# A change to a kernel

A Trainium2 kernel in raw Bass. Each change is traced through the code before it is run; then its result is given, and at the end why.

## The inputs

The reference program's inputs, by name, type and shape:

~~~text
L0_attn_Z_in: float32 [4, 256, 256]
L0_attn_A_l: float32 [32, 32]
L0_attn_r_l: float32 [1]
L0_attn_B_l: float32 [32, 32]
L0_attn_C_l: float32 [32, 32]
L0_ffn_rn_pre1: float32 [256]
L0_ffn_rn_pre2: float32 [256]
L0_ffn_rn_post1: float32 [256]
L0_ffn_rn_post2: float32 [256]
L0_ffn_rn_post: float32 [256]
L0_ffn_w_gate: float32 [256, 1024]
L0_ffn_w_up: float32 [256, 1024]
L0_ffn_w_down: float32 [1024, 256]
L0_ffn_router_w: float32 [256, 8]
L0_ffn_router_scale: float32 [256]
L0_ffn_per_expert_scale: float32 [8]
L0_ffn_we_gate: float32 [8, 256, 128]
L0_ffn_we_up: float32 [8, 256, 128]
L0_ffn_we_down: float32 [8, 128, 256]
L1_attn_w_dkv: float32 [128, 256]
L1_attn_w_q: float32 [256, 256]
L1_attn_w_uk: float32 [256, 128]
L1_attn_w_uv: float32 [256, 128]
L1_attn_w_o: float32 [256, 256]
L1_ffn_wg: float32 [256, 8]
L1_ffn_w1: float32 [8, 128, 256]
L1_ffn_w2: float32 [8, 256, 128]
~~~

## The kernel

This version passes the check below. Parts that the changes do not touch are left out, as marked.

~~~python
from collections import namedtuple
from contextlib import ExitStack
import concourse.bass as bass
from concourse import mybir
F32 = mybir.dt.float32
F32R = mybir.dt.float32r
U32 = mybir.dt.uint32
ALU = mybir.AluOpType
ACT = mybir.ActivationFunctionType
AX = mybir.AxisListType
P = 128
D = 256
TOKENS = 1024
TILES = TOKENS // P
BT = 4
BLK = BT * P
# ... lines 17 to 20 left out
U1 = E
# ... lines 22 to 26 left out
HD = D // HEADS
SLOT = 32
SEQ = 256
LAG = 2
# ... lines 31 to 41 left out
WA = 2 * D + 2 * P + D + D + 2 * D
W_Q, W_C, W_K, W_V, W_O = 0, 2 * D, 3 * D, 4 * D, 5 * D
PAIRS = HEADS // 2
PAIR = 2 * HD
K_ROWS = 3 * PAIR
# ... lines 47 to 52 left out
LN_STEPS = (57, 61)
Z_STEP = 66
HALF = PAIRS // 2
SLOTS = 16
STACKED = 16 * 9
HALVES = SLOTS // HALF
Stage = namedtuple("Stage", "s kind p gap k before after d0 d1")
FAR = 3.0e38
NA = 3
N_SETUP = 6
def program(nc, x_in, w0, w1, wr, pre, posts, att0, r0, ident_in, cap_in, iota_in, wa, rows_in, bias_in, split_out, z_rows, y_rows,
            out,
            stages=STAGES):
    with ExitStack() as ctx:
# ... lines 67 to 70 left out
        ps = ctx.enter_context(nc.psum_tensor("ps", [P, 8, 512], F32))
# ... lines 72 to 90 left out
        gel = sb("gel", [P, 2, BLK])
        act32 = sb("act32", [P, 2, BLK])
# ... lines 93 to 158 left out
        ch = sb("ch", [P, BLK], F32R)
        cl = sb("cl", [P, BLK], F32R)
        qh = sb("qh", [P, 2, BLK], F32R)
        ql = sb("ql", [P, 2, BLK], F32R)
        kh, kl = ah, al
        qs = sb("qs", [P, SLOTS, SEQ], F32R)
# ... lines 165 to 174 left out
        pad = sb("pad", [P, 2 * SEQ], F32R)
# ... lines 176 to 195 left out
        z_s = sem("z_ready")
# ... lines 197 to 207 left out
        ah1_s = sem("hidden1_hi_ready")
        al1_s = sem("hidden1_lo_ready")
        down1_s = sem("down1_ready")
# ... lines 211 to 217 left out
        msq_s = sem("moe_squares")
# ... lines 219 to 262 left out
        written_s = [[sem(f"{kind}_written{m}") for m in range(2)] for kind in "qk"]
        rows_s = sem("k_rows_rounded")
        pad_zero_s = sem("zeros_ready")
        pad_s = sem("k_rows_spread")
        stack_s = [sem(f"stacks_loaded{i}") for i in range(HALVES)]
# ... lines 268 to 306 left out
        for i, (s, kind) in enumerate(chain):
            p = NORMS.index((s, 0))
            plan.append(Stage(s, kind, p, NORMS.index((s, 1)) - p, blocks[kind],
                              chain[i - 1][1] if i else None, chain[i + 1][1] if i + 1 < len(chain) else None,
                              blocks["ffn0"], blocks["ffn1"]))
# ... lines 312 to 314 left out
        for st in plan:
# ... lines 316 to 359 left out
        def units(st, b, kind):
            return {"ffn0": U0, "ffn1": U1}[kind] * ({"ffn0": st.d0, "ffn1": st.d1}[kind] + b * (st.kind == kind))
        def before(st, b):
            return st.kind if b else st.before
        def first_later(n):
            return f0 and n < U1
        def up_bank(n):
# ... lines 367 to 375 stand in the diff
            if not f0 or n < 2:
                return 6 - 2 * (n % 2)
            return 2 if n == 2 else 4 + 2 * (n % 2)
        attn1_p = [st.p for st in plan if st.kind == "attn1"][0]
        blocks_before_attn1 = [st.d1 for st in plan if st.kind == "attn1"][0] if "attn1" in stages else 0
        def prepare_at(st, b):
            return 5 if b == 0 and st.before != "ffn0" else 4
        last_ffn0 = max(st.s for st in plan if st.kind == "ffn0")
        WL = 4
# ... lines 385 to 397 left out
        def pair_scores(gp):
            bank = ps[:, gp % 2, :]
            return bank[:, 0:SEQ], bank[:, SEQ:2 * SEQ], ps[:, MISC_BANK, 0:SEQ]
# ... lines 401 to 405 left out
        def _(sp):
            def load_x(b):
                parts = 1 if b else 2
                for i in range(parts):
                    lo, hi = BT * b + BT * i // parts, BT * b + BT * (i + 1) // parts
                    sp.dma_start(x[:, lo:hi, :], x_in[P * lo:P * hi, :].rearrange("(t p) d -> p t d", p=P))\
                      .then_inc(x_in_s[2 * i + b], 16)
            def store(lo, hi):
                sp.dma_start(out[P * lo:P * hi, :].rearrange("(t p) d -> p t d", p=P), x[:, lo:hi, :]).then_inc(out_s, 16)
            def write(b, m, kind):
                hi, lo, hi_s, lo_s = ((qh, ql, qh_s, ql_s), (kh, kl, kh_s, kl_s))[kind]
                sp.wait_ge(hi_s, 2 * b + m + 1)
                sp.wait_ge(lo_s, 2 * b + m + 1)
                for i, src in enumerate((hi, lo)):
                    sp.dma_start(split_out[kind, i, b, P * m:P * (m + 1), :], src[:, m, :].bitcast(F32))\
                      .then_inc(written_s[kind][m], 16)
            def read(h):
                n, m, i = h // 2, h % 2, h % HALVES
                b, cols, rows = n // 2, slice(n % 2 * SEQ, (n % 2 + 1) * SEQ), slice(P * m, P * (m + 1))
# ... lines 425 to 435 stand in the diff
                    for e in range(2):
                        r = PAIR * part + HD * e
                        sp.dma_start(ks[r:r + HD, slots, e, :].bitcast(F32), src[e]).then_inc(stack_s[i], 16)
            def load_weights(u):
                if u >= NST:
                    sp.wait_ge(w_lo, u - NST + 1)
                src, n = (w0[u], 3 * D) if u < U0 else (w1[u - U0], 2 * D)
                sp.dma_start(stage[:, u % NST, 0:n], src).then_inc(stage_s[u % NST], 16)
            def load_rows(n):
                q = pair_no(n)
                if n % U0 >= DENSE + Z_RING:
                    sp.wait_ge(ztp_ps, q - Z_RING + 1)
                sp.dma_start(z_slot(n), slot_rows(z_rows, n)).then_inc(zrow_s[q % Z_RING], 16)
            def store_rows(n):
                sp.wait_ge(y_s, pair_no(n) + 1)
                sp.dma_start(slot_rows(y_rows, n), y_slot(n)).then_inc(yrow_s[n % 2], 16)
# ... lines 452 to 456 left out
            sp.wait_ge(setup_rt, 1)
            sp.dma_start(z_rows.rearrange("(t p) d -> p t d", p=P),
                         tmp[:, 0:1, :].broadcast_to([P, SLOT_TILES, D])).then_inc(zero_in_s, 16)
            for fb in range(1, f0):
                later = [later_weights(fb, v) for v in range(DENSE)]
                later = [U0 + c for c in later if c is not None]
                if later:
                    sp.wait_ge(ztp_ps, PAIRS0 * (fb - 1))
                for u in later:
                    load_weights(u)
                sp.wait_ge(w_lo, later[-1] + 1 if later else U0)
                sp.wait_ge(scat_s, 16 * BT * TOP0 * fb)
                for i in range(Z_RING):
                    load_rows(U0 * fb + DENSE + i)
                for v in range(DENSE, LAST + 2):
                    if v + Z_RING < LAST:
                        load_rows(U0 * fb + v + Z_RING)
                    if v == LAST - 1 and fb == f0 - 1:
                        sp.wait_ge(ztp_ps, PAIRS0 * fb)
# ... lines 476 to 479 left out
            if "attn1" in stages:
                for b in range(2):
                    sp.wait_ge(x_s[b], last_ffn0 + 1)
                sp.dma_start(wa_raw, wa).then_inc(wa_s, 16)
                sp.dma_start(bias[:, :], bias_in).then_inc(sel_in_s, 16)
                sp.dma_start(rows_raw, rows_in).then_inc(sel_in_s, 16)
                sp.wait_ge(pad_zero_s, 1)
                for part in range(3):
                    for e in range(2):
                        r = PAIR * part + HD * (1 - e)
                        sp.dma_start(ks[r:r + HD, :, e, :].bitcast(F32),
                                     pad[0:HD, 0:SEQ].bitcast(F32).rearrange("p (o q) -> p o q", o=1)
                                     .broadcast_to([HD, SLOTS, SEQ])).then_inc(zero_s, 16)
                sp.wait_ge(rows_s, 1)
                sp.dma_start(ks[K_ROWS:P, :, :, :].rearrange("p s e q -> p s (e q)").bitcast(F32),
                             pad[K_ROWS:P, :].bitcast(F32).rearrange("p (o q) -> p o q", o=1)
                             .broadcast_to([P - K_ROWS, SLOTS, 2 * SEQ])).then_inc(pad_s, 16)
                sp.wait_ge(zero_s, 6 * 16)
# ... lines 498 to 505 left out
            sp.wait_ge(x_s[0], len(stages))
            store(0, BT)
            sp.wait_ge(x_half_s, 1)
            store(BT, BT + 2)
            sp.wait_ge(x_s[1], len(stages))
            store(BT + 2, TILES)
            sp.wait_ge(out_s, 48)
        @block.gpsimd
        def _(pool):
# ... lines 515 to 523 left out
            def ln_scale(p):
# ... lines 525 to 536 left out
                if p:
                    pool.wait_ge(z_s, p)
# ... lines 539 to 555 left out
            def hidden_lo(st, b):
                after_ffn0 = before(st, b) == "ffn0"
                if after_ffn0:
                    moe_rms(f0 - 1)
                    sum_rms(f0 - 1)
                for c in range(U1):
                    n = U1 * (st.k + b) + c
                    hi, lo = hidden_parts(n)
                    if after_ffn0 and c < NA:
# ... lines 565 to 581 stand in the diff
                        cols = slice(i * WA // WL, (i + 1) * WA // WL)
                        if i == 0:
                            pool.wait_ge(wah_s, 1)
                        nc.gpsimd.tensor_tensor(wa_l[:, cols], wa_raw[:, cols], wa_h[:, cols].bitcast(F32),
                                                ALU.subtract).then_inc(wal_s, 1)
# ... lines 587 to 601 left out
            def gather(fb, t):
# ... lines 603 to 607 left out
                for r, rows in ((0, macc), (1, tmp)):
                    nc.gpsimd.indirect_dma_start(
                        rows[:, t, :], None, y_rows,
# ... lines 611 to 624 left out
            for st in plan:
                for b in range(2):
                    if st.kind == "ffn1":
                        if before(st, b) == "ffn0":
                            gather_all(f0 - 1)
                        hidden_lo(st, b)
                    elif st.kind == "ffn0":
# ... lines 632 to 645 left out
                    elif b == 0:
                        ln_scale(st.p + 1)
                        for hd in range(4 * HEADS):
                            if hd == LN_STEPS[0] - TURN + 1:
                                ln_scale(st.p + 2)
                            mask(hd)
                if st.kind == "ffn1" and st.k == 0 and "attn1" in stages:
# ... lines 653 to 660 left out
        def _(pe):
# ... lines 662 to 665 left out
            def transposes(p):
                pe.wait_ge(z_s, p + 1)
# ... lines 668 to 686 left out
            def logits(bank, n):
                pe.wait_ge(lgt_s, n + 1)
                for t in range(BT):
                    mm = pe.transpose(ps[:, bank, t * E:(t + 1) * E], lgt[:, t * P:(t + 1) * P], ident[0:E, 0:E])
# ... lines 691 to 697 stand in the diff
            def block_start(st, b):
                if before(st, b) == "ffn0":
                    pe.wait_ge(prod_s, units(st, b, "ffn0") - 1)
                if before(st, b) == "ffn1":
                    pe.wait_ge(ah1_s, units(st, b, "ffn1"))
# ... lines 703 to 708 left out
            def routed_start(st, b):
                n = units(st, b, "ffn0")
                which, bank = (0, 2) if st.kind == "ffn0" else (1, 3)
                down0(n - LAG)
# ... lines 713 to 733 left out
            def dense_block(st, b):
                for c in range(U0):
# ... lines 736 to 749 left out
                    if c >= LAG:
                        down0(c - LAG)
# ... lines 752 to 871 left out
            def down0(n):
# ... lines 873 to 891 left out
                for t in range(BT):
                    o = ps[:, base + t // 2, (t % 2) * D:(t % 2 + 1) * D]
                    start = (c == 0 and t % 2 == 0) if c < J0 else True
                    mm = split3(o, ah[:, n % NA, t * P:(t + 1) * P], al[:, n % NA, t * P:(t + 1) * P],
                                w0d_h[:, c, :], w0d_l[:, c, :], start, c >= J0 - 1, skip_group_check=c < J0)
                mm.then_inc(down_s, 1)
            def ffn1(st):
                k = st.k
                for b in range(2):
                    for c in range(U1):
                        n, fb = U1 * (k + b) + c, k + b
                        last_out = before(st, b) == "attn1"
                        if c == 0:
# ... lines 905 to 909 left out
                            if fb:
                                pe.wait_ge(tk, TK * routed["ffn1", fb - 1] + 1)
                            if after_first(st, b):
                                pe.wait_ge(acc_s, E + NA)
# ... lines 914 to 924 left out
                        if first_later(n) and n >= 5:
                            pe.wait_ge(ah1_s, n - 1)
                        elif n >= 3:
                            pe.wait_ge(ah1_s, n - 2)
                        for kc in range(KC):
                            mm = split3(ps[:, up_bank(n), :], w1_h[:, c, kc * P:(kc + 1) * P], w1_l[:, c, kc * P:(kc + 1) * P],
                                        zh[:, kc, :], zl[:, kc, :], kc == 0, kc == KC - 1)
                        mm.then_inc(h1_s, 1)
                        if c == 1 and not first_later(n):
                            logits(3, routed["ffn1", fb])
# ... lines 935 to 944 stand in the diff
                pe.wait_ge(al1_s, n + 1)
                if f0 and NA <= n < NA + 2:
                    pe.wait_ge(acc_s, E + n - 2)
                elif n >= (NA if f0 else 2):
                    pe.wait_ge(acc_s, E + n - 1)
                if n == 1:
                    pe.wait_ge(dn_s, f0)
                if n == 2 and f0:
                    pe.wait_ge(tk, TK * routed["ffn1", 0] + 1)
                if "attn1" in stages and n == U1 * 2:
                    pe.wait_ge(yt_s, 8)
                for t in range(BT):
# ... lines 957 to 963 stand in the diff
                pe.wait_ge(wal_s, WL)
                split_ready(p)
# ... lines 966 to 969 left out
                pe.wait_ge(acc_s, E + U1 * st.d1 - 1)
# ... lines 971 to 1002 left out
                if st.after != "ffn1":
# ... lines 1004 to 1045 left out
            def scores(hd):
# ... lines 1047 to 1049 left out
                if e == 0:
                    if gp % HALF == 0:
                        h = gp // HALF
                        pe.wait_ge(stack_s[h % HALVES], STACKED * (h // HALVES + 1))
                    if gp == 0:
                        for done in (kh_s, kl_s):
                            pe.wait_ge(done, 2)
                        pe.wait_ge(acc_s, E + U1 * blocks_before_attn1)
# ... lines 1058 to 1062 left out
                pe.matmul(second[e], qs[0:K_ROWS, slot, P:SEQ], k_both[:, e, :], start=True, stop=True).then_inc(s_ps, 1)
            def shift_turn(g):
                if g == 0:
# ... lines 1066 to 1068 left out
                    pe.wait_ge(acc_s, E + U1 * blocks_before_attn1)
# ... lines 1070 to 1136 left out
            def attn0_mt(a, i):
                z = z2[:, a, :, :]
                if i == 0:
                    pe.wait_ge(z_s, NORMS.index((1, a)) + 1)
# ... lines 1141 to 1170 left out
            for st in plan:
                {"ffn0": ffn0, "ffn1": ffn1, "attn1": attn1}[st.kind](st)
            last = st._replace(before=st.kind, d0=f0, d1=blocks["ffn1"])
            left_downs(last, 0)
        @block.scalar
        def _(act):
            def weights_hi(u):
                act.wait_ge(stage_s[u % NST], 16 * (u // NST + 1))
                raw = stage[:, u % NST, :]
                if u < U0:
                    if u == 0:
                        act.wait_ge(pre_s, 16)
                    for kc in range(KC):
                        nc.scalar.activation(w0u_h[:, u, kc, :, :], raw[:, kc * D:(kc + 1) * D], ACT.Copy,
                                             scale=pre_c[:, int(u >= J0), kc:kc + 1])
# ... lines 1186 to 1199 stand in the diff
                    nc.scalar.activation(zh[:, kc, :], ps[:, kc, :], ACT.Copy).then_inc(zh_s, 1)
            def squares(i, src, wait, before, done, tiles=range(BT)):
                if before[1]:
                    act.wait_ge(*before)
                for t in tiles:
                    act.wait_ge(*wait(t))
                    a = nc.scalar.activation(sq[:, t, :], src(t), ACT.Square, accum_out=ssq[:, i, t:t + 1])
                if BT - 1 in tiles:
# ... lines 1208 to 1214 left out
            def gelu(n):
# ... lines 1216 to 1218 left out
                if pair(n):
                    m = len(pair_tiles(n))
                    nc.scalar.activation(gel[:, n % 2, 0:m * P].rearrange("p (t h) -> p t h", t=m),
                                         ps[:, 1, 0:m * D].rearrange("p (t g h) -> p t g h", t=m, g=2)[:, :, 0, :],
                                         ACT.Gelu_apprx_tanh).then_inc(gelu_s, 1)
                else:
                    nc.scalar.activation(gel[:, n % 2, :], ps[:, 2 * (n % 2), :], ACT.Gelu_apprx_tanh).then_inc(gelu_s, 1)
            def act_hi(n):
                if pair(n):
                    act.wait_ge(at_ps, pair_no(n) + 1)
                    w = P * len(pair_tiles(n))
                    dst, src = ah[:, n % NA, 0:w], ps[:, 2, (n % 2) * D:(n % 2) * D + w]
                else:
                    act.wait_ge(prod_s, n + 1)
                    dst, src = ah[:, n % NA, :], act32[:, n % 2, :]
                if n >= NA:
                    act.wait_ge(down_s, n - NA + 1)
# ... lines 1236 to 1250 left out
            def scale_first(fb, t):
                act.wait_ge(gath_s[t], 16 * TOP0 * fb)
                act.wait_ge(gate_s, fb)
                nc.scalar.activation(macc[:, t, :], macc[:, t, :], ACT.Copy, scale=gate_w[:, fb % 2, t, 0:1])\
                  .then_inc(scaled_s, 1)
# ... lines 1256 to 1258 left out
            def moe_squares(fb, tiles=range(BT)):
                squares(1, lambda t: macc[:, t, :], lambda t: (mc_s, BT * (fb - 1) + t + 1) if fb else (acc_s, E),
                        (dsq_s, fb + 1), msq_s, tiles)
# ... lines 1262 to 1285 left out
            def routed_block(st, b):
                fb = st.k + b
                a, host = hosted(fb), HOST
                for v in range(U0):
# ... lines 1290 to 1308 left out
                    elif v:
# ... lines 1310 to 1325 left out
                    if v == (2 if fb == 1 else 4):
                        moe_squares(fb - 1)
                    if v == 2 and fb > 1:
                        for t in range(BT):
                            scale_first(fb - 1, t)
                    if v == FIN - 1:
                        sum_squares(fb - 1)
# ... lines 1333 to 1367 stand in the diff
                    if before(st, b) == "ffn0":
                        first_block(st)
                        continue
                    for c in range(U1):
                        n, fb = U1 * (k + b) + c, k + b
                        if c == 0:
# ... lines 1374 to 1379 left out
                            logits_t_out(routed["ffn1", fb], 3)
                        if c == 0 and before(st, b) == "attn1":
                            act.wait_ge(ob_ps, 8)
                        hidden(n)
                        if c == 2:
                            exps(routed["ffn1", fb])
                        if c == prepare_at(st, b) + 1 and p + b + 1 < norms:
                            normalise(p + b + 1)
# ... lines 1388 to 1390 left out
                        if fb == 1 and c == 4 and "attn1" in stages:
                            act.wait_ge(sel_in_s, 32)
                            nc.scalar.activation(pad[K_ROWS:P, :], rows_raw, ACT.Copy).then_inc(rows_s, 1)
            def q_hi(b, m):
                act.wait_ge(q_ps, 2 * b + m + 1)
                if b:
                    act.wait_ge(written_s[0][m], 32)
                nc.scalar.activation(qh[:, m, :], ps[:, q_bank(b, m), :], ACT.Copy, scale=-(HD ** -0.5)).then_inc(qh_s, 1)
            def c_hi(b):
                act.wait_ge(c_ps, b + 1)
                nc.scalar.activation(ch[:, :], ps[:, c_bank(b), :], ACT.Copy).then_inc(ch_s, 1)
            def k_hi(b, m):
                act.wait_ge(k_ps, 2 * b + m + 1)
                if b:
                    act.wait_ge(written_s[1][m], 32)
                nc.scalar.activation(kh[:, m, :], ps[:, k_bank(b, m), :], ACT.Copy).then_inc(kh_s, 1)
            def v_out(n):
                act.wait_ge(v_ps, n + 1)
                act.wait_ge(wal_s, WL + 2)
                if n >= 2:
                    act.wait_ge(pv_ps, 4 * (n - 1))
# ... lines 1412 to 1417 stand in the diff
                c_hi(0)
                q_hi(0, 0)
                q_hi(0, 1)
                k_hi(0, 0)
# ... lines 1422 to 1427 stand in the diff
                q_hi(1, 0)
                k_hi(1, 0)
                q_hi(1, 1)
                k_hi(1, 1)
                for s in range(4 * HEADS + SUM):
# ... lines 1433 to 1435 left out
                                out_hi(n, t)
                    if s % GROUP == 1 and GROUP < s < 4 * HEADS + GROUP:
# ... lines 1438 to 1445 stand in the diff
                        v_out(2 + V_STEPS.index(s - 1))
                    if s == Z_STEP + 1 and st.after:
                        z_hi(p + 2)
                if st.after != "ffn1":
                    out_hi(3, 0)
                    out_hi(3, 1)
            def shift_out(g):
# ... lines 1453 to 1456 left out
                nc.scalar.activation(qs[K_ROWS:P, slot:slot + 2, :],
# ... lines 1458 to 1464 left out
            def out_t(g):
# ... lines 1466 to 1468 left out
                nc.scalar.activation(ot[g // 4 % 2][:, g % 4, :], ps[:, PV_BANK, g % 2 * SEQ:(g % 2 + 1) * SEQ], ACT.Copy).then_inc(ot_s, 1)
# ... lines 1470 to 1476 left out
            def attn0_relu(a, i):
                act.wait_ge(sc_ps_s, 2 * a + i + 1)
                nc.scalar.activation(att[:, i, :, :], ps[:, 6 + i, :], ACT.Relu).then_inc(att_s, 1)
# ... lines 1480 to 1489 left out
            for st in plan:
                {"ffn0": ffn0, "ffn1": ffn1, "attn1": attn1}[st.kind](st)
        @block.vector
        def _(dve):
# ... lines 1494 to 1496 left out
            def weights_lo(u):
                dve.wait_ge(w_hi, u + 1)
                raw = stage[:, u % NST, :]
                if u < U0:
# ... lines 1501 to 1505 left out
                    V.tensor_tensor(w0d_l[:, u, :], raw[:, 2 * D:3 * D], w0d_h[:, u, :].bitcast(F32),
                                    ALU.subtract).then_inc(w_lo, 1)
                else:
                    V.tensor_tensor(w1_l[:, u - U0, :], raw[:, 0:2 * D], w1_h[:, u - U0, :].bitcast(F32),
                                    ALU.subtract).then_inc(w_lo, 1)
            def router_weights():
# ... lines 1512 to 1520 left out
                V.tensor_tensor(wr_l[:, :, :, 0:E], wr_raw[:, :, :, :], wr_h[:, :, :, 0:E].bitcast(F32),
                                ALU.subtract).then_inc(wr_split, 1)
            def ln_stats(p):
# ... lines 1524 to 1534 left out
                if p:
                    dve.wait_ge(z_s, p)
# ... lines 1537 to 1539 left out
            def normalise(p):
                b = NORMS[p][1]
                dve.wait_ge(zs_s, p + 1)
                if p >= 2:
                    last = last_norm(p)
                    if stages[NORMS[last][0]] == "attn0":
                        dve.wait_ge(sc_ps_s, 2 * b + 2)
                        dve.wait_ge(xz_s, b + 1)
                    else:
                        dve.wait_ge(zt_s, KC * zt_count(last))
                for t in range(BT):
                    i = V.tensor_scalar(z2[:, b, t, :], x[:, BT * b + t, :], mv[:, t, 0:1], zs[:, t:t + 1],
                                        ALU.subtract, ALU.mult)
                i.then_inc(z_s, 1)
            def z_lo(p):
                for kc in range(KC):
                    dve.wait_ge(zh_s, KC * (zt_count(p) - 1) + kc + 1)
                    V.tensor_tensor(zl[:, kc, :], ps[:, kc, :], zh[:, kc, :].bitcast(F32), ALU.subtract).then_inc(zl_s, 1)
# ... lines 1558 to 1565 left out
            def shift_logits(n, top):
# ... lines 1567 to 1571 left out
                V.tensor_tensor(lsh[:, :, :], lg[:, :, :], mx[:, :, 0:1].broadcast_to([P, BT, E]),
                                ALU.subtract).then_inc(lsh_s, 1)
# ... lines 1574 to 1585 left out
            def expert_weights(n, kind, slot):
                dve.wait_ge(lex_s, n + 1)
                tdone()
                tstep(V.tensor_tensor(em[:, :, :], lex[:, :, :], selm[:, :, :], ALU.mult))
                tdone()
                tstep(V.tensor_reduce(esum[:, :], em[:, :, :], AX.X, ALU.add))
                tdone()
                tstep(V.reciprocal(erec[:, :], esum[:, :]))
                tdone()
                tstep(V.tensor_tensor(gs[:, :, :], em[:, :, :], erec[:, :].rearrange("p (t o) -> p t o", o=1)
                                      .broadcast_to([P, BT, E]), ALU.mult))
                tdone()
                if kind == "ffn0":
                    pes = post_b[:, 3 * D:3 * D + E].rearrange("p (o e) -> p o e", o=1).broadcast_to([P, BT, E])
                    tstep(V.tensor_tensor(aff[:, slot, :, :], gs[:, :, :], pes, ALU.mult))
                else:
                    V.tensor_scalar(gs1[:, :, :], gs[:, :, :], 1.0, None, ALU.add).then_inc(step, 1)
                    steps["f1"] = steps.get("f1", 0) + 1
                    dve.wait_ge(step, 1 + KC + 2 * steps["f1"] - 1)
                    V.tensor_tensor(gs1[:, :, :], gs1[:, :, :], gs[:, :, :], ALU.subtract).then_inc(step, 1)
                    dve.wait_ge(step, 1 + KC + 2 * steps["f1"])
                    tstep(V.scalar_tensor_tensor(aff[:, slot, :, :], gs1[:, :, :], 0.5, selm[:, :, :], ALU.mult, ALU.mult))
                assert steps["tk"] == TK * (n + 1)
# ... lines 1609 to 1642 left out
            def act_lo(n):
                dve.wait_ge(ah_s, n + 1)
                if n >= NA:
                    dve.wait_ge(down_s, n - NA + 1)
                if pair(n):
                    w = P * len(pair_tiles(n))
                    dst, src, hi = al[:, n % NA, 0:w], ps[:, 2, (n % 2) * D:(n % 2) * D + w], ah[:, n % NA, 0:w]
                else:
                    dst, src, hi = al[:, n % NA, :], act32[:, n % 2, :], ah[:, n % NA, :]
                V.tensor_tensor(dst, src, hi.bitcast(F32), ALU.subtract).then_inc(al_s, 1)
            def rows_lo(n):
                dve.wait_ge(zph_s, pair_no(n) + 1)
                w, (hi, lo) = P * len(pair_tiles(n)), z_pair(n)
                V.tensor_tensor(lo[:, :, 0:w], ps[:, 0, :].rearrange("p (c q) -> p c q", c=KC)[:, :, 0:w],
                                hi[:, :, 0:w].bitcast(F32), ALU.subtract).then_inc(zpl_s, 1)
# ... lines 1658 to 1715 left out
            def combine(fb, t):
                dve.wait_ge(gath_s[t], 16 * TOP0 * fb)
                dve.wait_ge(scaled_s, BT * (fb - 1) + t + 1)
                V.scalar_tensor_tensor(macc[:, t, :], tmp[:, t, :], gate_w[:, fb % 2, t, 1:2], macc[:, t, :],
                                       ALU.mult, ALU.add).then_inc(mc_s, 1)
# ... lines 1721 to 1729 left out
            def moe_weigh(fb, tiles=range(BT)):
                if fb == 0:
                    dve.wait_ge(acc_s, E)
                    dve.wait_ge(zero_in_s, 16)
                for t in tiles:
                    if fb:
                        dve.wait_ge(mc_s, BT * (fb - 1) + t + 1)
                    V.tensor_tensor(tmp[:, t, :], macc[:, t, :], post_b[:, D:2 * D], ALU.mult).then_inc(mw_s, 1)
# ... lines 1738 to 1758 left out
            def left_acc(st, b, i):
                if before(st, b) == "ffn0":
                    acc0(units(st, b, "ffn0") - i)
                if before(st, b) == "ffn1":
                    acc1(units(st, b, "ffn1") - i)
# ... lines 1764 to 1794 left out
            def routed_block(st, b):
                fb = st.k + b
                a, host = hosted(fb), HOST
                for v in range(U0):
# ... lines 1799 to 1818 left out
                    elif v:
# ... lines 1820 to 1834 left out
                    if v == 3:
                        moe_weigh(fb - 1)
                    if v == 1:
                        left_acc(st, b, 1)
                        if fb > 1:
                            dense_norm(fb - 1)
                    if v == 2 and fb > 1:
                        for t in range(BT):
                            combine(fb - 1, t)
                    if v == FIN:
                        finish0(fb - 1, 1 - b)
                    if v == LAST:
                        expert_weights(routed["ffn0", fb], "ffn0", fb % 2)
# ... lines 1848 to 1860 left out
                        if v == host + 4:
                            prepare(2 * fb + 1, 0)
            def first_block(st):
# ... lines 1864 to 1892 stand in the diff
                    if before(st, b) == "ffn0":
                        first_block(st)
                        continue
                    for c in range(U1):
                        n, fb = U1 * (k + b) + c, k + b
                        after_attn1 = before(st, b) == "attn1"
# ... lines 1899 to 1906 stand in the diff
                            if after_attn1:
                                out_norm(3, 0)
                                out_norm(3, 1)
                            if after_attn1:
# ... lines 1911 to 1918 stand in the diff
                            acc1(n - 3)
                        if c == 1 and after_attn1:
                            out_add(st.p - 2, 3, 0)
                            out_add(st.p - 2, 3, 1)
                        if c == 1:
                            take_logits(routed["ffn1", fb], 3)
                            shift_logits(routed["ffn1", fb], 4)
                        if c == 2:
                            expert_weights(routed["ffn1", fb], "ffn1", fb % 2)
                        first = prepare_at(st, b)
                        if c == first or c == first + 1:
                            prepare(p + b + 1, c - first)
                if st.after is None:
                    for i in (3, 2, 1):
                        acc1(U1 * (k + 2) - i)
            def stage_of(fb):
                return [st.s for st in plan if st.kind == "ffn1" and st.k == fb // 2 * 2][0]
# ... lines 1936 to 1948 stand in the diff
                    if t == 1 and n == U1 * blocks["ffn1"] - 1:
                        i.then_inc(x_half_s, 1)
                i.then_inc(acc_s, 1)
# ... lines 1952 to 1954 left out
            def q_lo(b, m):
                dve.wait_ge(qh_s, 2 * b + m + 1)
                if b:
                    dve.wait_ge(written_s[0][m], 32)
                V.scalar_tensor_tensor(ql[:, m, :], ps[:, q_bank(b, m), :], -(HD ** -0.5), qh[:, m, :].bitcast(F32),
                                       ALU.mult, ALU.subtract).then_inc(ql_s, 1)
            def c_lo(b):
                dve.wait_ge(ch_s, b + 1)
                V.tensor_tensor(cl[:, :], ps[:, c_bank(b), :], ch[:, :].bitcast(F32), ALU.subtract).then_inc(cl_s, 1)
            def k_lo(b, m):
                dve.wait_ge(kh_s, 2 * b + m + 1)
                if b:
                    dve.wait_ge(written_s[1][m], 32)
                V.tensor_tensor(kl[:, m, :], ps[:, k_bank(b, m), :], kh[:, m, :].bitcast(F32), ALU.subtract)\
                 .then_inc(kl_s, 1)
            def attn1(st):
                p = st.p
                left_acc(st, 0, 3)
# ... lines 1973 to 1980 stand in the diff
                k_lo(0, 1)
                z_lo(p + 1)
                c_lo(1)
                q_lo(1, 0)
                for s in range(4 * HEADS + SUM):
# ... lines 1986 to 2004 left out
                    if s in LN_STEPS:
                        prepare(p + 2, LN_STEPS.index(s))
                if st.after != "ffn1":
# ... lines 2008 to 2013 left out
            def bias_min(hd):
# ... lines 2015 to 2022 left out
                for s, cols, c, j in parts:
                    i = V.tensor_tensor_reduce(s, s, bias[:, cols], 1.0, FAR, ALU.add, ALU.min,
                                               nmin[:, hd // GROUP % 2, c, j:j + 1])
                i.then_inc(sm_s, 1)
            def shifts(g):
                cols = shift[:, g % 2, :, :]
                return nmin[:, g % 2, :, :], cols[:, :, K_ROWS:K_ROWS + 2], cols[:, :, K_ROWS + 2:K_ROWS + 4]
            def shift_hi(g):
                m, hi, lo = shifts(g)
# ... lines 2032 to 2036 left out
                V.tensor_copy(hi.bitcast(F32R), m).then_inc(shh_s, 1)
            def shift_lo(g):
                m, hi, lo = shifts(g)
                dve.wait_ge(shh_s, g + 1)
                V.tensor_tensor(lo, m, hi, ALU.subtract).then_inc(shl_s, 1)
# ... lines 2042 to 2074 left out
            def attn0_xz(a):
                dve.wait_ge(z_s, NORMS.index((1, a)) + 1)
# ... lines 2077 to 2095 left out
def kernel(**inputs):
# ... lines 2097 to 2118 left out
    rows = np.zeros((P - K_ROWS, 2, SEQ), np.float32)
    for e in range(2):
        rows[e, e] = rows[2 + e, e] = -1.0
# ... lines 2122 to 2137 left out
    split_out = nc.dram_tensor("split_out", (2, 2, 2, D, BLK), F32, kind="Internal").ap()
# ... lines 2139 to 2142 left out
~~~

## The check

Each version is built for the chip and then run in the instruction-level simulator with its race detector on. The run must end, and the outputs must be finite and agree with the reference within bounds. A version can fail by a data race, a semaphore race, a deadlock, NaN or inf, wrong values, a read of memory that it has not written, or a refusal by the build. The simulator fills memory that was never written with NaN and refuses most reads of bytes that still belong to an earlier tile. The race detector takes semaphore waits and drains, with what follows from them, as order. Queue order serves between TensorE's matmuls and transposes, except in the row-tile case below; on another engine it does not order a compute instruction's write after an earlier compute instruction's read, whatever the distance. It also counts as data races, when nothing orders them, two engines on one PSUM bank and 32-partition quadrant, reads included; two matmuls from different row tiles of one tiling mode into one bank and quadrant; and two Pool instructions in which different Q7 cores both read or both write the same 16 partitions, the cores being counted from each operand's start partition. A wait on an engine's compute instruction covers its earlier compute instructions. Most reads of SBUF or PSUM bytes last written under another tensor's name are refused, padding included.

## Change 1, to the kernel above

~~~diff
--- before.py
+++ after.py
@@ -367,9 +367,15 @@
             if first_later(n) and n >= 3:
                 return (n + 1) % 2
             return n % 3
+        def own_place(n):
+            return first_later(n) and n >= 5
+        def hidden_act(n):
+            if own_place(n):
+                return pad[:, :].bitcast(F32) if n == 5 else gel[:, n - 6, :]
+            return act32[:, n % 2, :]
         def hidden_parts(n):
-            if first_later(n) and n >= 6:
-                return qh[:, n - 6, :], ql[:, n - 6, :]
+            if own_place(n):
+                return (ch[:, :], cl[:, :]) if n == 5 else (qh[:, n - 6, :], ql[:, n - 6, :])
             slot = (U0 * f0 + n) % NA
             return ah[:, slot, :], al[:, slot, :]
         def down_base(n):
@@ -425,11 +431,12 @@
                 slots = slice(HALF * i, HALF * (i + 1))
                 if h >= HALVES:
                     sp.wait_ge(t_ps, 2 * HALF * (h - HALVES + 1))
-                sp.wait_ge(written_s[0][m], 32 * (b + 1))
-                for part, hl in enumerate((0, 1, 0)):
-                    sp.dma_start(qs[PAIR * part:PAIR * (part + 1), slots, :].bitcast(F32),
-                                 split_out[0, hl, b, rows, cols].rearrange("(a r) q -> r a q", r=PAIR))\
-                      .then_inc(stack_s[i], 16)
+                if h:
+                    sp.wait_ge(written_s[0][m], 32 * (b + 1))
+                    for part, hl in enumerate((0, 1, 0)):
+                        sp.dma_start(qs[PAIR * part:PAIR * (part + 1), slots, :].bitcast(F32),
+                                     split_out[0, hl, b, rows, cols].rearrange("(a r) q -> r a q", r=PAIR))\
+                          .then_inc(stack_s[i], 16)
                 sp.wait_ge(written_s[1][m], 32 * (b + 1))
                 for part, hl in enumerate((0, 0, 1)):
                     src = split_out[1, hl, b, rows, cols].rearrange("(a e r) q -> e r a q", e=2, r=HD)
@@ -565,17 +572,17 @@
                         continue
                     if after_ffn0 and c == NA:
                         pool.wait_ge(al1_s, NA)
-                    if after_ffn0 and c == NA + 1:
                         pool.wait_ge(x_s[1], last_ffn0 + 1)
                     if n == U1 and "attn1" in stages:
                         for i in range(2):
                             pool.wait_ge(x_s[i], last_ffn0 + 1)
+                        pool.wait_ge(al1_s, U1 - 2)
                         nc.gpsimd.memset(pad[0:HD, :].bitcast(F32), 0.0).then_inc(pad_zero_s, 1)
                     pool.wait_ge(ah1_s, n + 1)
-                    if n >= NA and not (first_later(n) and n >= 6):
-                        pool.wait_ge(down1_s, n - NA + 1)
-                    nc.gpsimd.tensor_tensor(lo, act32[:, n % 2, :], hi.bitcast(F32), ALU.subtract).then_inc(al1_s, 1)
-                    if c == prepare_at(st, b):
+                    if n >= NA and not own_place(n):
+                        pool.wait_ge(down1_s, 2 * (n - NA + 1))
+                    nc.gpsimd.tensor_tensor(lo, hidden_act(n), hi.bitcast(F32), ALU.subtract).then_inc(al1_s, 1)
+                    if c == (NA if after_ffn0 else prepare_at(st, b)):
                         ln_scale(norm(st, b) + 1)
                     if st.k + b == 1 and c >= U1 - WL and "attn1" in stages:
                         i = c - (U1 - WL)
@@ -691,7 +698,7 @@
                 mm.then_inc(lg_ps_s, 1)
             def left_downs(st, b):
                 if before(st, b) == "ffn1":
-                    for i in (LAG + 1,) if after_first(st, b) else (LAG, 1):
+                    for i in (LAG + 3, LAG + 2) if after_first(st, b) else (LAG, 1):
                         down1(units(st, b, "ffn1") - i)
             def after_first(st, b):
                 return f0 and st.kind == "ffn1" and st.k + b == 1
@@ -935,10 +942,11 @@
                         if first_later(n):
                             if LAG < c < 6:
                                 down1(n - LAG - 1)
-                            if c == 7:
-                                down1(3)
-                                down1(4)
-                        elif c >= LAG or after_first(st, b):
+                        elif after_first(st, b):
+                            down1(n - LAG - 1)
+                            if c == U1 - 1:
+                                down1(n - LAG)
+                        elif c >= LAG:
                             down1(n - LAG)
             def down1(n):
                 c, (hi, lo) = n % U1, hidden_parts(n)
@@ -957,7 +965,8 @@
                     mm = split3(ps[:, down_base(n) + t // 2, (t % 2) * D:(t % 2 + 1) * D],
                                 hi[:, t * P:(t + 1) * P], lo[:, t * P:(t + 1) * P],
                                 w1_h[:, c, D:], w1_l[:, c, D:], True, True)
-                mm.then_inc(down1_s, 1)
+                    if t % 2:
+                        mm.then_inc(down1_s, 1)
             def attn1(st):
                 p = st.p
                 block_start(st, 0)
@@ -1186,14 +1195,15 @@
                     nc.scalar.activation(w0d_h[:, u, :], raw[:, 2 * D:3 * D], ACT.Copy).then_inc(w_hi, 1)
                 else:
                     nc.scalar.activation(w1_h[:, u - U0, :], raw[:, 0:2 * D], ACT.Copy).then_inc(w_hi, 1)
-            def normalise(p):
+            def normalise(p, tiles=range(BT)):
                 b = NORMS[p][1]
                 act.wait_ge(shift_z_s, p - BY_ACT + 1)
                 act.wait_ge(zt_s, KC * zt_count(last_norm(p)))
-                for t in range(BT):
+                for t in tiles:
                     a = nc.scalar.activation(z2[:, b, t, :], x[:, BT * b + t, :], ACT.Identity, bias=shift_z[:, t:t + 1],
                                              scale=zs[:, t:t + 1])
-                a.then_inc(z_s, 1)
+                if BT - 1 in tiles:
+                    a.then_inc(z_s, 1)
             def z_hi(p):
                 for kc in range(KC):
                     act.wait_ge(zt_s, KC * (zt_count(p) - 1) + kc + 1)
@@ -1333,35 +1343,34 @@
             def hidden(n):
                 act.wait_ge(h1_s, n + 1)
                 hi, _ = hidden_parts(n)
-                if n >= NA and not (first_later(n) and n >= 6):
-                    act.wait_ge(down1_s, n - NA + 1)
-                if n >= 2:
+                if n >= NA and not own_place(n):
+                    act.wait_ge(down1_s, 2 * (n - NA + 1))
+                if n >= 2 and not own_place(n):
                     act.wait_ge(al1_s, n - 1)
                 elif n == 0 and f0:
                     act.wait_ge(al_s, U0 * f0)
-                nc.scalar.activation(act32[:, n % 2, :], ps[:, up_bank(n), :], ACT.Relu)
+                nc.scalar.activation(hidden_act(n), ps[:, up_bank(n), :], ACT.Relu)
                 nc.scalar.activation(hi, ps[:, up_bank(n), :], ACT.Relu).then_inc(ah1_s, 1)
             def first_block(st):
                 last = f0 - 1
                 z_hi(st.p)
                 left_hi(st, 0)
+                scale_first(last, 0)
                 logits_t_out(routed["ffn1", 0], 3)
                 dense_squares(last)
+                hidden(0)
+                scale_first(last, 1)
+                moe_squares(last, (0,))
+                scale_first(last, 2)
                 exps(routed["ffn1", 0])
-                scale_first(last, 0)
-                scale_first(last, 1)
-                hidden(0)
-                scale_first(last, 2)
-                moe_squares(last, (0, 1))
+                scale_first(last, 3)
                 hidden(1)
-                scale_first(last, 3)
-                moe_squares(last, (2, 3))
+                moe_squares(last, (1, 2, 3))
                 hidden(2)
                 sum_squares(last)
-                for n in (3, 4, 5, 6):
+                for n in (3, 4, 5, 6, 7):
                     hidden(n)
                 normalise(st.p + 1)
-                hidden(7)
             def ffn1(st):
                 p, k = st.p, st.k
                 for b in range(2):
@@ -1412,6 +1421,12 @@
                 t = 2 * (n % 2)
                 nc.scalar.activation(va[:, t:t + 2, :, 0:HD], ps[:, v_bank(n), :].rearrange("p (t h d) -> p t h d", t=2, d=HD),
                                      ACT.Copy).then_inc(v_s, 1)
+            def read_first():
+                act.wait_ge(written_s[0][0], 32)
+                for part, hl in enumerate((0, 1, 0)):
+                    act.dma_start(qs[PAIR * part:PAIR * (part + 1), 0:HALF, :].bitcast(F32),
+                                  split_out[0, hl, 0, 0:P, 0:SEQ].rearrange("(a r) q -> r a q", r=PAIR))\
+                       .then_inc(stack_s[0], 16)
             def attn1(st):
                 p = st.p
                 z_hi(p)
@@ -1422,6 +1437,7 @@
                 k_hi(0, 1)
                 normalise(p + 1)
                 z_hi(p + 1)
+                read_first()
                 v_out(0)
                 v_out(1)
                 c_hi(1)
@@ -1438,8 +1454,8 @@
                         shift_out(s // GROUP - 1)
                     if TURN <= s < 4 * HEADS + TURN:
                         probs(s - TURN)
-                    if s == LN_STEPS[1]:
-                        normalise(p + 2)
+                    if LN_STEPS[1] <= s < LN_STEPS[1] + BT:
+                        normalise(p + 2, (s - LN_STEPS[1],))
                     if s > SUM and (s - SUM) % GROUP == 1:
                         out_t((s - SUM) // GROUP)
                     if s - 1 in V_STEPS:
@@ -1864,29 +1880,30 @@
                 last, n = f0 - 1, routed["ffn1", 0]
                 z_lo(st.p)
                 left_lo(st, 0)
+                combine(last, 0)
+                moe_weigh(last, (0,))
                 take_logits(n, 3)
                 shift_logits(n, 4)
-                for t in range(2):
+                hidden_lo(0)
+                for t in (1, 2):
                     combine(last, t)
                     moe_weigh(last, (t,))
-                expert_weights(n, "ffn1", 0)
-                hidden_lo(0)
-                for t in range(2, BT):
-                    combine(last, t)
-                moe_weigh(last, (2, 3))
+                combine(last, 3)
+                moe_weigh(last, (3,))
                 dense_norm(last)
                 hidden_lo(1)
                 moe_norm(last)
+                hidden_lo(2)
                 sum_weigh(last)
-                hidden_lo(2)
                 finish0(last, 1)
                 prepare(st.p + 1, 0)
-                for c in range(4):
+                expert_weights(n, "ffn1", 0)
+                for c in range(3):
                     acc1(c)
             def hidden_lo(n):
                 hi, lo = hidden_parts(n)
                 dve.wait_ge(ah1_s, n + 1)
-                V.tensor_tensor(lo, act32[:, n % 2, :], hi.bitcast(F32), ALU.subtract).then_inc(al1_s, 1)
+                V.tensor_tensor(lo, hidden_act(n), hi.bitcast(F32), ALU.subtract).then_inc(al1_s, 1)
             def ffn1(st):
                 p, k = st.p, st.k
                 for b in range(2):
@@ -1899,8 +1916,8 @@
                         after_first = f0 and fb == 1
                         if c == 0 and after_first:
                             z_lo(p + b)
+                            left_acc(st, b, 5)
                             left_acc(st, b, 4)
-                            left_acc(st, b, 3)
                         elif c == 0:
                             left_acc(st, b, 3)
                             z_lo(p + b)
@@ -1911,8 +1928,11 @@
                                 out_lo(3, 0)
                                 out_lo(3, 1)
                         if after_first:
-                            if c in (1, 2):
-                                left_acc(st, b, 3 - c)
+                            if c == 1:
+                                left_acc(st, b, 3)
+                            if c == 2:
+                                left_acc(st, b, 2)
+                                left_acc(st, b, 1)
                         elif c < 2:
                             left_acc(st, b, 2 - c)
                         if c >= 3:
@@ -1936,13 +1956,14 @@
             def acc1(n):
                 fb, e = divmod(n, U1)
                 b, base, total = fb % 2, down_base(n), E + n
-                dve.wait_ge(down1_s, n + 1)
                 if e == 0:
                     dve.wait_ge(tk, TK * (routed["ffn1", fb] + 1))
                     dve.wait_ge(x_s[b], stage_of(fb))
                 if total:
                     dve.wait_ge(acc_s, total)
                 for t in range(BT):
+                    if t % 2 == 0:
+                        dve.wait_ge(down1_s, 2 * n + t // 2 + 1)
                     xt = x[:, BT * b + t, :]
                     i = V.scalar_tensor_tensor(xt, ps[:, base + t // 2, (t % 2) * D:(t % 2 + 1) * D],
                                                aff[:, b, t, e:e + 1], xt, ALU.mult, ALU.add)
@@ -1973,8 +1994,8 @@
                 z_lo(p)
                 left_acc(st, 0, 2)
                 left_acc(st, 0, 1)
+                c_lo(0)
                 prepare(p + 1, 0)
-                c_lo(0)
                 q_lo(0, 0)
                 q_lo(0, 1)
                 k_lo(0, 0)
~~~

### Trace

1. Hunks in diff order.
- `hidden_act`/`hidden_parts`: units 5, 6, 7 of the first later block move to pad/gel and ch, cl / qh, ql.
- `read`: for h=0 the three q loads leave SP.
- Pool `hidden_lo`: the `x_s` wait moves to c=3, an `al1_s` wait precedes the pad memset, the `down1_s` targets double, `ln_scale` moves to c=3.
- PE: `left_downs` is (5, 4), the downs lag by 3, and `down1_s` rises twice per unit.
- ACT: `normalise` takes tiles, `hidden` changes its waits, `first_block` is reordered, `read_first` is added, and the step-61 normalise is spread out.
- DVE: `first_block` is reordered, `left_acc` counts change, `acc1` waits per bank, `c_lo(0)` comes earlier.

2. Operands. pad is `[P, 2*SEQ]` = 512 columns, equal to BLK = 4*128. gel is `[P, 2, BLK]`, and gel[:, 0] and gel[:, 1] serve n=6 and 7. ch and cl are F32R `[P, BLK]`, as the split matmul's other parts are. ACT writes all of pad and ch before Pool reads them, because Pool waits `ah1_s` ≥ 6. All of it is SBUF, so Pool may read it. Nothing grows.

3. Does hidden(6) overwrite gel under a reader? Its ffn0 readers are the products, upstream of `al_s`. hidden(0) waits `al_s` ≥ U0*f0, and hidden(6) follows that on ACT. Closed.

4. Is pad reused too early? Pool's memset at n=8 waits `al1_s` ≥ 6, which is unit 5's own subtract on Pool; pad[0:HD] keeps each core on its own partitions. DVE gives counts 1 to 3, and Pool waits `al1_s` ≥ NA=3 before giving the fourth, so no different increments can meet a wait. ACT's write of pad[K_ROWS:P] sits after hidden(12), which waits `al1_s` ≥ 11. SP reads pad after `pad_zero_s` and `rows_s`. Closed.

5. act32 and the ah/al slots. hidden(5), (6) and (7) skip the waits and write private places. hidden(8) writes act32[0], last read by unit 4: `al1_s` ≥ 7 covers it. Its ah slot was last used by unit 2; `down1_s` ≥ 12 means unit 5 is down, so more than enough. hidden(9) shares its slot with unit 3, and 14 covers unit 6. hidden(10) shares with unit 4, and 16 covers unit 7. ch and cl are rewritten in attn1 behind `c_ps`, after down1(5) in PE order.

6. PE down schedule. First block: c=3, 4, 5 give down1(0), (1), (2). Block 1: `left_downs` gives 8-5=3 and 4; n=8 gives 5, n=9 gives 6, n=10 gives 7, and so on to n=15 giving 12 and then 13. The next left pair (LAG, 1) is 14 and 15. Each unit appears once.

7. Accumulation on DVE. `first_block` does acc1(0..2); block 1 does 3 and 4 at c=0, 5 at c=1, 6 and 7 at c=2, then n-3: 8 at n=11, 12 at n=15. The leftovers 13, 14, 15 match `left_acc` 3, 2, 1 in attn1.

8. Is there a cycle? PE at block 1 waits `acc_s` ≥ E+NA, which acc1(2) satisfies. down1(3) needs E+1 and down1(4) needs E+2. down1(5) needs E+4, so acc1(3), which DVE does at c=0 after `z_lo`; down1(3) precedes up(8). down1(6) needs acc1(4), c=0. down1(7) needs acc1(5), c=1, before `take_logits`. down1(8) needs acc1(6), c=2. hidden(n) waits for down1(n-3), which PE issues right after up(n). No ring forms.

9. Banks. `down_base`: 0→6, 1→4, 2→2, then odd 6 and even 4. up(8) uses bank 2, freed by acc1(2) through E+NA. Up banks 0 and 1 of units 6 and 7 are read by ACT before `normalise(st.p + 1)`, whose `z_s` PE awaits before the next transposes. With two increments per unit, acc1 t=0 waits 2n+1 and reads bank base while PE writes base+1, another bank; t=2 waits 2n+2. The Trainium skill's PSUM page says PSUM writes from matmuls land in issue order, so the count after t=1 covers the first bank. down1(n+2) waits acc1(n). Closed.

10. First-block order. ACT: scale 0, logits_t_out, dense_squares, hidden(0), scale 1, squares 0, scale 2, exps, scale 3, hidden(1), squares 1–3, hidden(2), sum_squares. DVE: combine 0, take/shift logits, hidden_lo(0), combine 1–3, dense_norm, hidden_lo(1), moe_norm, hidden_lo(2), sum_weigh. squares 0 needs combine 0; exps needs shift_logits, ahead of hidden_lo(0); hidden(2) needs hidden_lo(0). moe_norm needs the squares, all before hidden(2). `msq_s` rises once, with tile 3. Could scale 0 before logits_t_out block the gather? That needs the final y rows to hang on the logits; PE's order there is in left-out lines, and the printed lines show no such dependence.

11. Pool at c=3 waits `x_s[1]`, from finish0, which depends on sum_rms, run earlier on Pool. `ln_scale` then needs prepare, which DVE reaches without Pool's later units. expert_weights moves late but stays before acc1(0), and down1(2) asks only for TK*routed+1.

12. `read_first`. ACT waits `written_s[0][0]` ≥ 32, both hi and lo stores. Three loads from ACT plus six from SP give 9*16 = 144 = STACKED. Later increments of `stack_s[0]` follow SP's `t_ps` wait, after PE's wait. q_hi(1,0) comes after `read_first` on ACT, so the count stays 32. SP's store needs qh and ql, which ACT and DVE produce earlier. In attn1 the qs rows 0:K_ROWS have no earlier user, and split_out is read for b=0 while b=1 is written elsewhere. The Trainium skill's DMA page makes a full count mean landed data, which this uses.

13. normalise(p+2) runs at s=61..64, one tile each, and `z_s` rises at tile 3; z_hi comes at 67. The moved `c_lo(0)` needs only `ch_s` from c_hi(0), which waits on nothing in prepare(p+1).

14. Forecast: no fault is found. The riskiest new access is Pool's memset of pad after its use as unit 5's activation, closed by `pool.wait_ge(al1_s, U1 - 2)`. The residual risk is the earlier gather wait in ACT's first block, with PE lines unseen. A pass is expected.

Verdict before the run: it passes the check (chance of passing: 82 in 100).

### Result

The version passed the check. It also gave the right result on a Trainium2 chip.

## Why change 1 passed

A near version failed with a data race:

~~~text
RaceCondition: Single-core race (core 0)
WRITE(pad) without proper synchronization with prior op READ(pad) which is Pool instruction #107, but this WRITE is only synchronized with Pool instructions through #104.
Prior Instruction I-665 :  PL TensorTensor wait:S[hidden1_hi_ready]>=6 out=[dt.float32r@cl_set:[[512, 128], [1, 512]]] in=[dt.float32@pad_set:[[512, 128], [1, 512]], dt.float32@ch_set:[[512, 128], [1, 512]]] op=AluOpType.subtract  update:S[hidden1_lo_ready]++1
Current Instruction I-672 :  PL Memset wait:S[x_done1]>=3 out=[dt.float32@pad_set:[[512, 16], [1, 512]]] mode=Const constant=0  update:S[zeros_ready]++1
~~~

From that version to this one:

~~~diff
--- before.py
+++ after.py
@@ -577,4 +577,5 @@
                         for i in range(2):
                             pool.wait_ge(x_s[i], last_ffn0 + 1)
+                        pool.wait_ge(al1_s, U1 - 2)
                         nc.gpsimd.memset(pad[0:HD, :].bitcast(F32), 0.0).then_inc(pad_zero_s, 1)
                     pool.wait_ge(ah1_s, n + 1)
~~~

The place most easily broken is `pad`. Unit 5 of the first later block now keeps its activation there (`return pad[:, :].bitcast(F32) if n == 5`). Pool later clears the same tensor with `nc.gpsimd.memset(pad[0:HD, :].bitcast(F32), 0.0)`.

The near version differs by one line, `pool.wait_ge(al1_s, U1 - 2)`. Its message names the pair. I-665 is unit 5's subtract: it waits `hidden1_hi_ready` >= 6 and reads `pad`. I-672 is the memset on 16 partitions, whose printed wait is for `x_done1` and which is synchronized with Pool through #104, short of #107.

The count is exact. DVE gives `al1_s` 1 to 3 and Pool gives 4, 5 and 6 for units 3, 4 and 5. `U1 - 2` is 6, so the wait ends after unit 5's read.

The deciding rule comes from the check and the message: outside TensorE, queue order does not order a compute instruction's write after an earlier compute instruction's read. The GPSIMD page says a core starts the next instruction once it finishes its share of the last, so harm on a chip from this same-core pair is unproven; no chip run of the near version is shown.

Elsewhere, doubled `down1_s` targets match two increments per unit, and `read_first` with SP's six loads gives the 144 that PE awaits.

The trace in hindsight. Step 4 decided it: it asked whether `pad` is reused too early and closed that with `al1_s` >= 6, unit 5's own subtract, the very line the near version lacks. Step 14 named the same access as the riskiest. The counts in steps 5 to 9 and 12 agree with the code on recounting, with one exception. Step 9's "down1(n+2) waits acc1(n)" is false for the first units: down1(2) waits on `tk`, and down1(3) and down1(4) wait only for acc1(0) and acc1(1), as step 8 counts. Those waits still free banks 6 and 4, so the conclusion stands. Step 10 rested on left-out PE and Pool lines for the gather, and step 12's claim that the `qs` rows have no earlier user in attn1 rested on unprinted lines; the passing run shows only that neither place brought a deadlock or a race in the simulator.

To carry over. When a tensor gains a second use on an engine other than TensorE, check that a wait or an explicit drain puts the later write after the last earlier read, even when both are on that engine. Count which unit the awaited value stands for.
